# A change to a kernel

A Trainium2 kernel in Tile for eight cores. Each change is traced through the code before it is run; then its result is given, and at the end why.

## The reference

~~~python
import numpy as np
import jax
import jax.numpy as jnp
def _softmax(x, axis=-1):
    return jax.nn.softmax(x, axis=axis)
def _gelu(x):
    return jax.nn.gelu(x, approximate=True)
def _silu(x):
    return jax.nn.silu(x)
def _sigmoid(x):
    return jax.nn.sigmoid(x)
def _layernorm(x, axis=-1, eps=1e-05):
    m = jnp.mean(x, axis=axis, keepdims=True)
    v = jnp.var(x, axis=axis, keepdims=True)
    return (x - m) / jnp.sqrt(v + eps)
def _scatter_add(tgt, idx, src, axis=0):
    return tgt.at[idx].add(src)
def _segment_sum(src, seg, n):
    return jax.ops.segment_sum(src, seg, n)
kernel_name = 'mk_rec_standalone_d1_rec_r8_a2f685'
def setup_float32(seed: int=0):
    np.random.seed(seed)
    _w = jnp.asarray
    def _rec_inputs():
        import jax
        import jax.numpy as jnp
        _rk = jax.random.key(0)
        r_entity_idxs = jax.random.bernoulli(jax.random.fold_in(_rk, 1), 0.5, (1024, 12500)).astype(jnp.float32)
        return r_entity_idxs
    r_entity_idxs = _rec_inputs()
    def _L0_rec_setup():
        import jax, jax.numpy as jnp
        import numpy as np
        BATCH = 256
        N_ENTITIES = 12500
        LATENT = 128
        key = jax.random.key(0)
        k1, k2 = jax.random.split(key)
        entity_idxs = jax.random.randint(k1, (BATCH, N_ENTITIES), 0, 2).astype(jnp.float32)
        W = jax.random.normal(k2, (LATENT, N_ENTITIES), dtype=jnp.float32) * (1.0 / np.sqrt(N_ENTITIES))
        return {'entity_idxs': entity_idxs, 'W': W}
    _L0_rec_all = _L0_rec_setup()
    _L0_rec_in = {k: v for k, v in _L0_rec_all.items() if k in ('W',)}
    del _L0_rec_all
    return {'r_entity_idxs': r_entity_idxs, 'L0_rec_W': _L0_rec_in['W']}
def reference_float32(r_entity_idxs, L0_rec_W):
    import jax
    import jax.numpy as jnp
    def _L0_rec_ref(entity_idxs, W):
        import jax, jax.numpy as jnp
        import numpy as np
        BATCH = 256
        N_ENTITIES = 12500
        LATENT = 128
        entities = jnp.einsum('be,le->bl', entity_idxs, W)
        s = jnp.sum(entity_idxs, axis=1)
        s_safe = jnp.where(s != 0, s, 1.0)
        scale = jnp.where(s != 0, 1.0 / s_safe, 1.0)
        return entities * scale[:, None]
    y = _L0_rec_ref(r_entity_idxs, L0_rec_W)
    return y
_drawn_inputs = setup_float32
def setup_float32(seed=0):
    import zlib
    import numpy as np
    out = dict(_drawn_inputs(seed))
    spreads = {}
    factors = {}
    for name, (base, spread) in spreads.items():
        noise = np.random.default_rng([zlib.crc32(name.encode()), seed]).standard_normal(out[name].shape)
        drawn = base * np.exp(spread * noise) if base else spread * noise
        out[name] = jnp.asarray(drawn.astype(out[name].dtype))
    for name, factor in factors.items():
        out[name] = (out[name] * factor).astype(out[name].dtype)
    return out
def setup_inputs():
    return {k: jnp.asarray(v).astype(jnp.bfloat16) for k, v in setup_float32(0).items()}
def reference(**inputs):
    out = reference_float32(**{k: v.astype(jnp.float32) for k, v in inputs.items()})
    return jax.tree.map(lambda v: v.astype(jnp.bfloat16), out)
~~~

## The kernel

This version passes the check below.

~~~python
import concourse.bass as bass
from concourse import mybir
from concourse.libnrt import ArmIdentity
from concourse.masks import make_identity
from concourse.replica_groups import get_dma_mask_from_physical
BF = mybir.dt.bfloat16
F32 = mybir.dt.float32
U32 = mybir.dt.uint32
ALU = mybir.AluOpType
P = 128
E = 12500
CE = 1536
G = CE // 4
NB = 8
CB = G // 64
REM0 = 8 * CE
REM = E - REM0
LOADS = [(0, 4), (4, 8), (12, 4), (16, 4), (20, 4), (24, 4), (28, 4)]
POOL = {3: (2, 3)}
SETS = ((1, 0, 2, 4), (3, 5), (6, 7))
FIRST = (0, 4, 6)
REDUCER = {0: 7, 1: 6, 2: 3, 3: 4, 5: 5}
BLOCK = {r: k for k, r in REDUCER.items()}
OWN = [k for k in range(NB) if k not in REDUCER]
HL = 64
GROUPS = [list(range(8))]
PE_, ACT_, POOL_, SP_, DVE_ = (
    mybir.EngineType.PE,
    mybir.EngineType.Activation,
    mybir.EngineType.Pool,
    mybir.EngineType.SP,
    mybir.EngineType.DVE,
)
def input_shard_spec():
    return {}
def kernel(tc, ins, outs):
    nc = tc.nc
    x, w, out = ins["r_entity_idxs"], ins["L0_rec_W"], outs[0]
    phys_of = {a.logical: a.pa for a in (ArmIdentity(k, n=128) for k in range(128))}
    def mask(src, dst):
        return get_dma_mask_from_physical(phys_of[src].phys, phys_of[dst].phys)
    def units(dst, ranks):
        return sum(mask(dst - dst % 8 + q, dst).bit_count() for q in ranks)
    with (
        tc.tile_pool(name="sb", bufs=1) as sb,
        tc.tile_pool(name="ps", bufs=1, space=bass.MemoryType.PSUM) as ps,
        tc.manual_schedule(engines={PE_, ACT_, DVE_, POOL_, SP_}),
    ):
        ident = sb.tile([P, P], BF, name="ident")
        wst = sb.tile([P, 4, G], BF, name="wst")
        wtr = sb.tile([P, CB, P], U32, name="wtr")
        wt1 = sb.tile([P, CB, 2, 129], BF, name="wt1")
        xst = [
            sb.tile([P, n, G], BF, name=f"xst{h0}") for h0, n in LOADS
        ]
        def staged(k):
            for t, (h0, n) in zip(xst, LOADS):
                if h0 <= 4 * k < h0 + n:
                    return t[:].rearrange("p (h u) e -> p u h e", h=4)[:, k - h0 // 4]
        xtr = [sb.tile([P, CB, P], U32, name=f"xtr{k}") for k in range(NB)]
        xl = sb.tile([P, 4, 256], BF, name="xl")
        wl = sb.tile([P, 256], BF, name="wl")
        xlt = sb.tile([P, 2, 4 * P], BF, name="xlt")
        wlt = sb.tile([P, 2, 129], BF, name="wlt")
        part = [sb.tile([P, 130], BF, name=f"part{k}") for k in range(NB)]
        recv1 = sb.tile([P, 9, 130], BF, name="recv1")
        recv2 = sb.tile([P, len(OWN) - 1, 9, 130], BF, name="recv2")
        r7 = sb.tile([P, 2, 9, HL], BF, name="r7")
        gotl = sb.tile([P, 4, 130], BF, name="gotl")
        s67 = sb.tile([P, 9, 2], F32, name="s67")
        y = [sb.tile([P, len(b), P], BF, name=f"yq{q}") for q, b in enumerate(SETS)]
        y1 = sb.tile([P, P], BF, name="y1")
        gate = sb.tile([P, 2], U32, name="gate")
        small = sb.tile([P, 4, 2, 4], F32, name="small")
        part = [p[:] for p in part]
        for j, k in enumerate(OWN[:-1]):
            part[k] = recv2[:, j, 7, :]
        nc.vector.memset(wt1[:, :, :, 128:129], 1.0)
        nc.vector.memset(wlt[:, :, 128:129], 1.0)
        IH = ("i h", "h i", "h i")
        def place(k):
            return next((q, b.index(k)) for q, b in enumerate(SETS) if k in b)
        def rows(k, cols):
            q, t = place(k)
            n = len(SETS[q])
            v = x[FIRST[q] * P : (FIRST[q] + n) * P, cols]
            return v.rearrange(f"({IH[q]} t) e -> t i h e", h=4, t=n)[t]
        def load_piece(eng, r, k, j, h):
            eng.dma_start(
                out=xst[j][:, 4 * k + h - LOADS[j][0], :],
                in_=rows(k, slice(r * CE, (r + 1) * CE))[:, h, :].rearrange(
                    "i (g e) -> g i e", g=4
                ),
            )
        def load(eng, r, dst, src, groups=range(4)):
            for g in groups:
                c = r * CE + g * G
                eng.dma_start(
                    out=dst[32 * g : 32 * g + 32, :, :],
                    in_=src(slice(c, c + G)),
                )
        def load_block(eng, r, j, groups=range(4)):
            load(eng, r, xst[j][:], lambda c: rows(LOADS[j][0] // 4, c), groups)
        def load_left(eng, r):
            cols = slice(E - 256, E)
            if r < len(SETS):
                n = len(SETS[r])
                v = x[FIRST[r] * P : (FIRST[r] + n) * P, cols]
                eng.dma_start(out=xl[:, 0:n, :], in_=v.rearrange("(p t) e -> p t e", t=n))
            else:
                eng.dma_start(out=xl[0:1, 0, :], in_=x[0:1, cols])
        def pair(cols):
            return x[: 4 * P, cols].rearrange("(i s u) e -> u i s e", s=8, u=2)[0]
        for arm in tc.SwitchCoreId([SP_, POOL_], n=128):
            r = arm.logical % 8
            for h in range(LOADS[0][1]):
                load_piece(nc.gpsimd, r, 0, 0, h)
            n = P if r < len(SETS) else 1
            nc.gpsimd.dma_start(out=wl[0:n, :], in_=w[0:n, E - 256 : E])
            load(nc.sync, r, wst[:], lambda c: w[:, c].rearrange("(h i) e -> i h e", i=32))
            for j in range(1, len(LOADS) - 3):
                h0, n = LOADS[j]
                if n == 8:
                    load(nc.sync, r, xst[j][:], pair)
                else:
                    load_block(nc.sync, r, j, [g for g in range(4) if g not in POOL.get(j, ())])
                if n == 8:
                    load_left(nc.sync, r)
            for k, h in ((5, 0), (5, 1), (5, 2), (6, 1), (6, 3), (7, 0), (7, 2)):
                load_piece(nc.sync, r, k, k - 1, h)
        make_identity(nc, ident[:])
        def turn(dst, src, c0, c1):
            nc.vector.transpose(
                out=dst[:, :, c0:c1, :],
                in_=src[:, :, 64 * c0 : 64 * c1].bitcast(U32),
            )
        for c in range(0, CB, 2):
            turn(wtr[:].rearrange("p c (h i) -> p h c i", h=4), wst[:], c, c + 2)
            nc.scalar.copy(
                out=wt1[:, c : c + 2, :, 0:128].rearrange("p c t l -> p c l t"),
                in_=wtr[:, c : c + 2, :].bitcast(BF).rearrange("p c (l t) -> p c l t", t=2),
            )
        def keep_busy(acc, n):
            for _ in range(n):
                nc.tensor.matmul(
                    acc[:],
                    lhsT=wtr[:, CB - 1, 0:64].bitcast(BF),
                    rhs=wtr[:, CB - 2 : CB, :].bitcast(BF).rearrange("p c e -> p (c e)"),
                    start=True,
                    stop=True,
                )
        def evac(dst, acc):
            nc.scalar.copy(out=dst[:, 0:128], in_=acc[:, 0:128])
            nc.scalar.copy(out=dst.bitcast(F32)[:, 64:65], in_=acc[:, 128:129])
        def turns(k, sizes=(4,), cuts=((0, CB),)):
            t, h, dst = staged(k), 0, xtr[k][:].rearrange(f"p c ({IH[place(k)[0]]}) -> p h c i", h=4)
            for q, n in enumerate(sizes):
                for c0, c1 in cuts if q == len(sizes) - 1 else [(0, CB)]:
                    turn(dst[:, h : h + n], t[:, h : h + n, :], c0, c1)
                h += n
        def product(k, acc, l0=0, l1=129, cols=range(CB)):
            xb = xtr[k][:].bitcast(BF).rearrange("p c (b t) -> p c t b", t=2)
            for c in cols:
                for t in range(2):
                    nc.tensor.matmul(
                        acc[:, 0 : l1 - l0],
                        lhsT=xb[:, c, t, :],
                        rhs=wt1[:, c, t, l0:l1],
                        start=(c == 0 and t == 0),
                        stop=(c == CB - 1 and t == 1),
                    )
        sizes = [128, REM - 128]
        accr = ps.tile([P, 512], F32, name="accr")
        accl = ps.tile([P, 512], F32, name="accl")
        tp = accl[:].bitcast(BF).rearrange("p (q j e) -> p q j e", q=2, j=4)
        def left_turn(r):
            o, n = 256 - REM, len(SETS[r])
            wp = accr[:, 384:512].bitcast(BF).rearrange("p (q e) -> p q e", q=2)
            for q, sz in enumerate(sizes):
                c = slice(o + q * P, o + q * P + sz)
                nc.tensor.transpose(wp[0:sz, q, :], wl[:, c], ident[:])
                for t in range(n):
                    nc.tensor.transpose(tp[0:sz, q, t, :], xl[:, t, c], ident[:])
            for q, sz in enumerate(sizes):
                nc.scalar.copy(out=wlt[0:sz, q, 0:128], in_=wp[0:sz, q, :])
                nc.scalar.copy(
                    out=xlt[0:sz, q, 0 : n * P],
                    in_=tp[0:sz, q, 0:n, :].rearrange("p a e -> p (a e)"),
                )
        def left(r):
            dsts = [accr[:, 129 * i : 129 * i + 129] for i in range(3)] + [accl[:, 0:129]]
            for t, k in enumerate(SETS[r]):
                for q, sz in enumerate(sizes):
                    nc.tensor.matmul(
                        dsts[t],
                        lhsT=xlt[0:sz, q, t * P : t * P + P],
                        rhs=wlt[0:sz, q, :],
                        start=q == 0,
                        stop=q == 1,
                    )
            for t, k in enumerate(SETS[r]):
                src = dsts[t]
                if k in (6, 7):
                    nc.scalar.copy(out=s67[:, 8, k - 6 : k - 5], in_=src[:, 128:129])
                if k == 7:
                    for b in range(2):
                        nc.scalar.copy(out=r7[:, b, 8, :], in_=src[:, HL * b : HL * b + HL])
                elif k == 4:
                    evac(recv2[:, 0, 8, :], src)
                else:
                    evac(gotl[:, t, :], src)
        def fold(acc, srcs, n=P, start=False):
            for j, s in enumerate(srcs):
                nc.tensor.matmul(
                    acc[:, 0:n],
                    lhsT=ident[:],
                    rhs=s,
                    start=start and j == 0,
                    stop=j == len(srcs) - 1,
                    skip_group_check=True,
                )
        def sums(got):
            return got.bitcast(F32)[..., 64]
        def divisor(sm, parts):
            nc.vector.reduce_sum(out=sm[:, :, 0], in_=parts, axis=mybir.AxisListType.X)
            nc.vector.scalar_tensor_tensor(
                out=sm[:, :, 1],
                in0=sm[:, :, 0],
                scalar=0.0,
                in1=sm[:, :, 0],
                op0=ALU.is_equal,
                op1=ALU.add,
            )
            nc.vector.reciprocal(out=sm[:, :, 2], in_=sm[:, :, 1])
        with tc.collective(
            replica_groups=GROUPS, shared_outs=[recv1[:], recv2[:], r7[:], s67[:], y[0][:], y[1][:]], sems=7
        ) as cc:
            s1, s3a, s3b, s6near, s6far, s7a, s7b = cc.sems
            sent = [0] * 128
            def push(me, to, dst, src, sem):
                pa = phys_of[to]
                m = mask(me, to)
                sent[me] += m.bit_count()
                cc.remote_dma(
                    dst,
                    src,
                    remote_sem=sem,
                    local_sem=s6far,
                    dma_engine_mask=m,
                    pid=pa.pnc,
                    routing_id=pa.rid,
                )
            acc = [
                ps.tile([P, 512], F32, name=f"acc{k}", tag="acc", bufs=2)
                if k < 6 and k not in OWN
                else ps.tile([P, 512], F32, name=f"acc{k}")
                for k in range(NB)
            ]
            acc7 = [ps.tile([P, 512], F32, name="acc7b"), acc[NB - 1]]
            def row_block(k):
                if k:
                    turns(k, (2, 2) if k == 5 else (4,))
                else:
                    turns(k, (1, 1, 1, 1), ((0, CB // 2), (CB // 2, CB)))
                product(k, acc[k])
                evac(part[k], acc[k])
            def to_reducer(me, k):
                r = REDUCER[k]
                if me % 8 == r:
                    nc.gpsimd.tensor_copy(recv1[:, r, :], part[k])
                else:
                    push(me, me - me % 8 + r, recv1[:, me % 8, :], part[k], s1)
            def peers(r):
                return [q for q in range(8) if q != r]
            keep_busy(acc[NB - 1], 4)
            row_block(0)
            row_block(1)
            for arm in tc.SwitchCoreId([POOL_], n=128):
                for j, groups in POOL.items():
                    load_block(nc.gpsimd, arm.logical % 8, j, groups)
                for k, h in ((5, 3), (6, 0), (6, 2), (7, 1), (7, 3)):
                    if k == 6 and h == 0:
                        nc.gpsimd.tensor_copy(gate[:], xtr[1][:, 0, 0:2])
                    load_piece(nc.gpsimd, arm.logical % 8, k, k - 1, h)
            for arm in tc.SwitchCoreId([PE_, ACT_], n=128):
                if arm.logical % 8 < len(SETS):
                    left_turn(arm.logical % 8)
            row_block(2)
            for arm in tc.SwitchCoreId([PE_, ACT_], n=128):
                if arm.logical % 8 < len(SETS):
                    left(arm.logical % 8)
            row_block(3)
            row_block(4)
            row_block(5)
            turns(6, (2, 2), ((0, CB // 2), (CB // 2, CB)))
            product(6, acc[6])
            evac(part[6], acc[6])
            nc.scalar.copy(out=s67[:, 7, 0:1], in_=acc[6][:, 128:129])
            turn7, t7 = xtr[7][:].rearrange(f"p c ({IH[place(7)[0]]}) -> p h c i", h=4), staged(7)
            for h0, h1, c0, c1 in (
                (0, 2, 0, CB),
                (2, 3, 0, 2),
                (3, 4, 0, 2),
                (2, 4, 2, 4),
                (2, 4, 4, CB),
            ):
                turn(turn7[:, h0:h1], t7[:, h0:h1, :], c0, c1)
            product(7, acc7[1], HL, 129, range(2))
            product(7, acc7[0], 0, HL, range(2))
            product(7, acc7[1], HL, 129, range(2, CB))
            product(7, acc7[0], 0, HL, range(2, CB))
            nc.scalar.copy(out=s67[:, 7, 1:2], in_=acc7[1][:, HL : HL + 1])
            for b in (1, 0):
                nc.scalar.copy(out=r7[:, b, 7, :], in_=acc7[b][:, 0:HL])
            def y_of(k):
                q, t = place(k)
                return y[q][:, t, :]
            def store(eng, q):
                eng.dma_start(
                    out=out[FIRST[q] * P : (FIRST[q] + len(SETS[q])) * P, :].rearrange(
                        "(p t) l -> p t l", p=P
                    ),
                    in_=y[q][:],
                )
            for arm in tc.SwitchCoreId([PE_, ACT_, DVE_, POOL_, SP_], n=128):
                me, r = arm.logical, arm.logical % 8
                base = me - r
                if r < len(SETS):
                    for t, k in enumerate(SETS[r]):
                        if k in REDUCER:
                            push(me, base + REDUCER[k], recv1[:, 8, :], gotl[:, t, :], s1)
                        elif k == 6:
                            push(me, base, recv2[:, 1, 8, :], gotl[:, t, :], s6near)
                        elif k == 7:
                            push(me, base, s67[:, 8, :], s67[:, 8, :], s6near)
                            for b in range(2):
                                push(me, base, r7[:, b, 8, :], r7[:, b, 8, :], s6near)
                if not r:
                    nc.gpsimd.tensor_copy(gate[:].bitcast(BF)[:, 0:2], part[4][:, 0:2])
                for k in (4, 0, 1, 2, 3, 5, 6):
                    if k in REDUCER:
                        to_reducer(me, k)
                    elif r:
                        sem = s1 if k < 6 else s6far if r > 3 else s6near
                        push(me, base, recv2[:, OWN.index(k), r - 1, :], part[k], sem)
                if r:
                    sem7 = [s7b if r > 3 else s7a, s7a]
                    push(me, base, s67[:, r - 1, :], s67[:, 7, :], s6far)
                    for b in (1, 0):
                        push(me, base, r7[:, b, r - 1, :], r7[:, b, 7, :], sem7[b])
                if r in REDUCER.values():
                    cc.wait_inc(s1, units(me, peers(r) + [place(BLOCK[r])[0]]), acquire=[recv1[:]])
                    sm = small[:, 0, 0:1, :]
                    divisor(sm, sums(recv1[:].rearrange("p (n r) e -> p n r e", n=1)))
                    lo, hi = slice(0, HL), slice(HL, P)
                    fold(accr, [recv1[:, j, lo] for j in range(9)], HL, start=True)
                    nc.scalar.mul(y1[:, lo], accr[:, lo], sm[:, 0, 2:3])
                    fold(
                        acc[6], [recv1[:, j, hi] for j in range(9)], HL, start=True
                    )
                    nc.scalar.mul(y1[:, hi], acc[6][:, 0:HL], sm[:, 0, 2:3])
                    for c in (lo, hi):
                        push(me, base, y_of(BLOCK[r])[:, c], y1[:, c], (s3a, s3b)[place(BLOCK[r])[0]])
                if not r:
                    got = [recv2[:, 0, 0:7, :]]
                    cc.wait_inc(s1, units(me, peers(0)), acquire=got)
                    fold(acc[4], [recv2[:, 0, j, 0:128] for j in (8, *range(7))])
                    sm = small[:, 0, 0:1, :]
                    divisor(sm, sums(recv2[:, 0:1]))
                    nc.scalar.mul(y_of(4), acc[4][:, 0:128], sm[:, 0, 2:3])
                    got = recv2[:, 1, :, :]
                    near = [got[:, 0:3, :], got[:, 8, :], r7[:, :, 8, :], s67[:, 8, :]]
                    cc.wait_inc(s6near, units(me, [1, 2, 3, 2, 2, 2, 2]), acquire=near)
                    for b in (1, 0):
                        fold(acc7[b], [r7[:, b, 8, :]], HL)
                    fold(acc[6], [got[:, j, 0:128] for j in (8, 0, 1, 2)])
                    far = [got[:, 3:7, :], s67[:, 0:7, :]]
                    cc.wait_inc(
                        s6far,
                        units(me, [4, 5, 6, 7, *peers(0)]) + sent[me],
                        acquire=far,
                        block_collective=True,
                    )
                    fold(acc[6], [got[:, j, 0:128] for j in range(3, 7)])
                    sm = small[:, 1, :, :]
                    divisor(sm, s67[:].rearrange("p r b -> p b r"))
                    nc.vector.tensor_scalar_mul(y_of(6), acc[6][:, 0:128], sm[:, 0, 2:3])
                    for b in (1, 0):
                        if b:
                            got = [r7[:, :, 0:3, :], r7[:, 1, 3:7, :]]
                            cc.wait_inc(s7a, units(me, peers(0) + [1, 2, 3]), acquire=got)
                        else:
                            cc.wait_inc(s7b, units(me, [4, 5, 6, 7]), acquire=[r7[:, 0, 3:7, :]])
                        fold(acc7[b], [r7[:, b, j, :] for j in range(7)], HL)
                        c = slice(HL * b, HL * b + HL)
                        nc.scalar.mul(y_of(7)[:, c], acc7[b][:, 0:HL], sm[:, 1, 2:3])
                    near = [y_of(k) for k in range(3)]
                    cc.wait_inc(s3a, 2 * units(me, [3, 6, 7]), acquire=near)
                    store(nc.sync, 0)
                    cc.wait_inc(s3b, 2 * units(me, [4, 5]), acquire=[y[1][:]])
                    store(nc.gpsimd, 1)
                    store(nc.scalar, 2)
                if r:
                    cc.wait_inc(s6far, sent[me], block_collective=True)
~~~

## The check

Each version is built for the chip and then run in the instruction-level simulator with its race detector on. The run must end, and the outputs must be finite and agree with the reference within bounds. A version can fail by a data race, a semaphore race, a deadlock, NaN or inf, wrong values, a read of memory that it has not written, or a refusal by the build. The simulator fills memory that was never written with NaN and refuses most reads of bytes that still belong to an earlier tile. Tile gives a tile its slot at its first write; tiles of one tag take their slots in the order in which the code first writes them, while other ready work may be reordered; a deadlock over slots is found when the kernel is built.

## Change 1, to the kernel above

~~~diff
--- before.py
+++ after.py
@@ -19,8 +19,10 @@
 POOL = {3: (2, 3)}
 SETS = ((1, 0, 2, 4), (3, 5), (6, 7))
 FIRST = (0, 4, 6)
-REDUCER = {0: 7, 1: 6, 2: 3, 3: 4, 5: 5}
+REDUCER = {0: 7, 1: 6, 2: 4, 3: 1, 5: 5}
 BLOCK = {r: k for k, r in REDUCER.items()}
+LEFT = {0: (2, 4), 1: (1, 0), 2: (3, 5), 3: (6, 7)}
+LEFT_OF = {k: r for r, ks in LEFT.items() for k in ks}
 OWN = [k for k in range(NB) if k not in REDUCER]
 HL = 64
 GROUPS = [list(range(8))]
@@ -58,16 +60,16 @@
                 if h0 <= 4 * k < h0 + n:
                     return t[:].rearrange("p (h u) e -> p u h e", h=4)[:, k - h0 // 4]
         xtr = [sb.tile([P, CB, P], U32, name=f"xtr{k}") for k in range(NB)]
-        xl = sb.tile([P, 4, 256], BF, name="xl")
+        xl = sb.tile([P, 2, 256], BF, name="xl")
         wl = sb.tile([P, 256], BF, name="wl")
-        xlt = sb.tile([P, 2, 4 * P], BF, name="xlt")
+        xlt = sb.tile([P, 2, 2 * P], BF, name="xlt")
         wlt = sb.tile([P, 2, 129], BF, name="wlt")
         part = [sb.tile([P, 130], BF, name=f"part{k}") for k in range(NB)]
         recv1 = sb.tile([P, 9, 130], BF, name="recv1")
         recv2 = sb.tile([P, len(OWN) - 1, 9, 130], BF, name="recv2")
         r7 = sb.tile([P, 2, 9, HL], BF, name="r7")
-        gotl = sb.tile([P, 4, 130], BF, name="gotl")
-        s67 = sb.tile([P, 9, 2], F32, name="s67")
+        gotl = sb.tile([P, 2, 130], BF, name="gotl")
+        s7 = sb.tile([P, 9], F32, name="s7")
         y = [sb.tile([P, len(b), P], BF, name=f"yq{q}") for q, b in enumerate(SETS)]
         y1 = sb.tile([P, P], BF, name="y1")
         gate = sb.tile([P, 2], U32, name="gate")
@@ -103,10 +105,11 @@
             load(eng, r, xst[j][:], lambda c: rows(LOADS[j][0] // 4, c), groups)
         def load_left(eng, r):
             cols = slice(E - 256, E)
-            if r < len(SETS):
-                n = len(SETS[r])
-                v = x[FIRST[r] * P : (FIRST[r] + n) * P, cols]
-                eng.dma_start(out=xl[:, 0:n, :], in_=v.rearrange("(p t) e -> p t e", t=n))
+            if r in LEFT:
+                q, t = place(LEFT[r][0])
+                n = len(SETS[q])
+                v = x[FIRST[q] * P : (FIRST[q] + n) * P, cols].rearrange("(p t) e -> p t e", t=n)
+                eng.dma_start(out=xl[:], in_=v[:, t : t + 2, :])
             else:
                 eng.dma_start(out=xl[0:1, 0, :], in_=x[0:1, cols])
         def pair(cols):
@@ -115,7 +118,7 @@
             r = arm.logical % 8
             for h in range(LOADS[0][1]):
                 load_piece(nc.gpsimd, r, 0, 0, h)
-            n = P if r < len(SETS) else 1
+            n = P if r in LEFT else 1
             nc.gpsimd.dma_start(out=wl[0:n, :], in_=w[0:n, E - 256 : E])
             load(nc.sync, r, wst[:], lambda c: w[:, c].rearrange("(h i) e -> i h e", i=32))
             for j in range(1, len(LOADS) - 3):
@@ -173,23 +176,22 @@
         accr = ps.tile([P, 512], F32, name="accr")
         accl = ps.tile([P, 512], F32, name="accl")
         tp = accl[:].bitcast(BF).rearrange("p (q j e) -> p q j e", q=2, j=4)
-        def left_turn(r):
-            o, n = 256 - REM, len(SETS[r])
+        def left_turn():
+            o = 256 - REM
             wp = accr[:, 384:512].bitcast(BF).rearrange("p (q e) -> p q e", q=2)
             for q, sz in enumerate(sizes):
                 c = slice(o + q * P, o + q * P + sz)
                 nc.tensor.transpose(wp[0:sz, q, :], wl[:, c], ident[:])
-                for t in range(n):
+                for t in range(2):
                     nc.tensor.transpose(tp[0:sz, q, t, :], xl[:, t, c], ident[:])
             for q, sz in enumerate(sizes):
                 nc.scalar.copy(out=wlt[0:sz, q, 0:128], in_=wp[0:sz, q, :])
                 nc.scalar.copy(
-                    out=xlt[0:sz, q, 0 : n * P],
-                    in_=tp[0:sz, q, 0:n, :].rearrange("p a e -> p (a e)"),
+                    out=xlt[0:sz, q, :], in_=tp[0:sz, q, 0:2, :].rearrange("p a e -> p (a e)")
                 )
         def left(r):
-            dsts = [accr[:, 129 * i : 129 * i + 129] for i in range(3)] + [accl[:, 0:129]]
-            for t, k in enumerate(SETS[r]):
+            dsts = [accr[:, 129 * i : 129 * i + 129] for i in range(2)]
+            for t, k in enumerate(LEFT[r]):
                 for q, sz in enumerate(sizes):
                     nc.tensor.matmul(
                         dsts[t],
@@ -198,11 +200,10 @@
                         start=q == 0,
                         stop=q == 1,
                     )
-            for t, k in enumerate(SETS[r]):
+            for t, k in enumerate(LEFT[r]):
                 src = dsts[t]
-                if k in (6, 7):
-                    nc.scalar.copy(out=s67[:, 8, k - 6 : k - 5], in_=src[:, 128:129])
                 if k == 7:
+                    nc.scalar.copy(out=s7[:, 8:9], in_=src[:, 128:129])
                     for b in range(2):
                         nc.scalar.copy(out=r7[:, b, 8, :], in_=src[:, HL * b : HL * b + HL])
                 elif k == 4:
@@ -233,7 +234,7 @@
             )
             nc.vector.reciprocal(out=sm[:, :, 2], in_=sm[:, :, 1])
         with tc.collective(
-            replica_groups=GROUPS, shared_outs=[recv1[:], recv2[:], r7[:], s67[:], y[0][:], y[1][:]], sems=7
+            replica_groups=GROUPS, shared_outs=[recv1[:], recv2[:], r7[:], s7[:], y[0][:], y[1][:]], sems=7
         ) as cc:
             s1, s3a, s3b, s6near, s6far, s7a, s7b = cc.sems
             sent = [0] * 128
@@ -250,10 +251,9 @@
                     pid=pa.pnc,
                     routing_id=pa.rid,
                 )
+            turns_of = [ps.tile([P, 512], F32, name=f"acct{j}") for j in range(2)]
             acc = [
-                ps.tile([P, 512], F32, name=f"acc{k}", tag="acc", bufs=2)
-                if k < 6 and k not in OWN
-                else ps.tile([P, 512], F32, name=f"acc{k}")
+                ps.tile([P, 512], F32, name=f"acc{k}") if k in OWN else turns_of[k % 2 if k < 5 else 0]
                 for k in range(NB)
             ]
             acc7 = [ps.tile([P, 512], F32, name="acc7b"), acc[NB - 1]]
@@ -282,20 +282,10 @@
                     if k == 6 and h == 0:
                         nc.gpsimd.tensor_copy(gate[:], xtr[1][:, 0, 0:2])
                     load_piece(nc.gpsimd, arm.logical % 8, k, k - 1, h)
-            for arm in tc.SwitchCoreId([PE_, ACT_], n=128):
-                if arm.logical % 8 < len(SETS):
-                    left_turn(arm.logical % 8)
-            row_block(2)
-            for arm in tc.SwitchCoreId([PE_, ACT_], n=128):
-                if arm.logical % 8 < len(SETS):
-                    left(arm.logical % 8)
-            row_block(3)
-            row_block(4)
-            row_block(5)
+            for k in (2, 3, 4):
+                turns(k)
+            turns(5, (2, 2))
             turns(6, (2, 2), ((0, CB // 2), (CB // 2, CB)))
-            product(6, acc[6])
-            evac(part[6], acc[6])
-            nc.scalar.copy(out=s67[:, 7, 0:1], in_=acc[6][:, 128:129])
             turn7, t7 = xtr[7][:].rearrange(f"p c ({IH[place(7)[0]]}) -> p h c i", h=4), staged(7)
             for h0, h1, c0, c1 in (
                 (0, 2, 0, CB),
@@ -305,13 +295,12 @@
                 (2, 4, 4, CB),
             ):
                 turn(turn7[:, h0:h1], t7[:, h0:h1, :], c0, c1)
-            product(7, acc7[1], HL, 129, range(2))
-            product(7, acc7[0], 0, HL, range(2))
-            product(7, acc7[1], HL, 129, range(2, CB))
-            product(7, acc7[0], 0, HL, range(2, CB))
-            nc.scalar.copy(out=s67[:, 7, 1:2], in_=acc7[1][:, HL : HL + 1])
-            for b in (1, 0):
-                nc.scalar.copy(out=r7[:, b, 7, :], in_=acc7[b][:, 0:HL])
+            def last_block():
+                product(7, acc7[1], HL, 129, range(2))
+                product(7, acc7[0], 0, HL, range(2))
+                product(7, acc7[1], HL, 129, range(2, CB))
+                product(7, acc7[0], 0, HL, range(2, CB))
+                nc.scalar.copy(out=s7[:, 7:8], in_=acc7[1][:, HL : HL + 1])
             def y_of(k):
                 q, t = place(k)
                 return y[q][:, t, :]
@@ -325,14 +314,25 @@
             for arm in tc.SwitchCoreId([PE_, ACT_, DVE_, POOL_, SP_], n=128):
                 me, r = arm.logical, arm.logical % 8
                 base = me - r
-                if r < len(SETS):
-                    for t, k in enumerate(SETS[r]):
+                if r in LEFT:
+                    left_turn()
+                for k in (2, 3, 4, 5, 6):
+                    product(k, acc[k])
+                    evac(part[k], acc[k])
+                    if k == 2 and r in LEFT:
+                        left(r)
+                if r:
+                    last_block()
+                    for b in (1, 0):
+                        nc.scalar.copy(out=r7[:, b, 7, :], in_=acc7[b][:, 0:HL])
+                if r in LEFT:
+                    for t, k in enumerate(LEFT[r]):
                         if k in REDUCER:
                             push(me, base + REDUCER[k], recv1[:, 8, :], gotl[:, t, :], s1)
                         elif k == 6:
                             push(me, base, recv2[:, 1, 8, :], gotl[:, t, :], s6near)
                         elif k == 7:
-                            push(me, base, s67[:, 8, :], s67[:, 8, :], s6near)
+                            push(me, base, s7[:, 8:9], s7[:, 8:9], s6near)
                             for b in range(2):
                                 push(me, base, r7[:, b, 8, :], r7[:, b, 8, :], s6near)
                 if not r:
@@ -344,12 +344,11 @@
                         sem = s1 if k < 6 else s6far if r > 3 else s6near
                         push(me, base, recv2[:, OWN.index(k), r - 1, :], part[k], sem)
                 if r:
-                    sem7 = [s7b if r > 3 else s7a, s7a]
-                    push(me, base, s67[:, r - 1, :], s67[:, 7, :], s6far)
+                    push(me, base, s7[:, r - 1 : r], s7[:, 7:8], s7a)
                     for b in (1, 0):
-                        push(me, base, r7[:, b, r - 1, :], r7[:, b, 7, :], sem7[b])
+                        push(me, base, r7[:, b, r - 1, :], r7[:, b, 7, :], s7a if b else s7b)
                 if r in REDUCER.values():
-                    cc.wait_inc(s1, units(me, peers(r) + [place(BLOCK[r])[0]]), acquire=[recv1[:]])
+                    cc.wait_inc(s1, units(me, peers(r) + [LEFT_OF[BLOCK[r]]]), acquire=[recv1[:]])
                     sm = small[:, 0, 0:1, :]
                     divisor(sm, sums(recv1[:].rearrange("p (n r) e -> p n r e", n=1)))
                     lo, hi = slice(0, HL), slice(HL, P)
@@ -369,35 +368,34 @@
                     divisor(sm, sums(recv2[:, 0:1]))
                     nc.scalar.mul(y_of(4), acc[4][:, 0:128], sm[:, 0, 2:3])
                     got = recv2[:, 1, :, :]
-                    near = [got[:, 0:3, :], got[:, 8, :], r7[:, :, 8, :], s67[:, 8, :]]
-                    cc.wait_inc(s6near, units(me, [1, 2, 3, 2, 2, 2, 2]), acquire=near)
+                    last_block()
+                    near = [got[:, 0:3, :], got[:, 8, :], r7[:, :, 8, :], s7[:, 8:9]]
+                    cc.wait_inc(s6near, units(me, [1, 2, 3, 3, 3, 3, 3]), acquire=near)
                     for b in (1, 0):
                         fold(acc7[b], [r7[:, b, 8, :]], HL)
                     fold(acc[6], [got[:, j, 0:128] for j in (8, 0, 1, 2)])
-                    far = [got[:, 3:7, :], s67[:, 0:7, :]]
                     cc.wait_inc(
                         s6far,
-                        units(me, [4, 5, 6, 7, *peers(0)]) + sent[me],
-                        acquire=far,
+                        units(me, [4, 5, 6, 7]) + sent[me],
+                        acquire=[got[:, 3:7, :]],
                         block_collective=True,
                     )
                     fold(acc[6], [got[:, j, 0:128] for j in range(3, 7)])
-                    sm = small[:, 1, :, :]
-                    divisor(sm, s67[:].rearrange("p r b -> p b r"))
-                    nc.vector.tensor_scalar_mul(y_of(6), acc[6][:, 0:128], sm[:, 0, 2:3])
-                    for b in (1, 0):
-                        if b:
-                            got = [r7[:, :, 0:3, :], r7[:, 1, 3:7, :]]
-                            cc.wait_inc(s7a, units(me, peers(0) + [1, 2, 3]), acquire=got)
-                        else:
-                            cc.wait_inc(s7b, units(me, [4, 5, 6, 7]), acquire=[r7[:, 0, 3:7, :]])
-                        fold(acc7[b], [r7[:, b, j, :] for j in range(7)], HL)
-                        c = slice(HL * b, HL * b + HL)
-                        nc.scalar.mul(y_of(7)[:, c], acc7[b][:, 0:HL], sm[:, 1, 2:3])
+                    sm = small[:, 1, 0:1, :]
+                    divisor(sm, sums(recv2[:, 1:2]))
+                    nc.scalar.mul(y_of(6), acc[6][:, 0:128], sm[:, 0, 2:3])
+                    cc.wait_inc(s7a, 2 * units(me, peers(0)), acquire=[r7[:, 1, 0:7, :], s7[:, 0:7]])
+                    fold(acc7[1], [r7[:, 1, j, :] for j in range(7)], HL)
+                    sm = small[:, 2, 0:1, :]
+                    divisor(sm, s7[:].rearrange("p (n r) -> p n r", n=1))
+                    nc.vector.tensor_scalar_mul(y_of(7)[:, HL:P], acc7[1][:, 0:HL], sm[:, 0, 2:3])
+                    cc.wait_inc(s7b, units(me, peers(0)), acquire=[r7[:, 0, 0:7, :]])
+                    fold(acc7[0], [r7[:, 0, j, :] for j in range(7)], HL)
+                    nc.scalar.mul(y_of(7)[:, 0:HL], acc7[0][:, 0:HL], sm[:, 0, 2:3])
                     near = [y_of(k) for k in range(3)]
-                    cc.wait_inc(s3a, 2 * units(me, [3, 6, 7]), acquire=near)
+                    cc.wait_inc(s3a, 2 * units(me, [4, 6, 7]), acquire=near)
                     store(nc.sync, 0)
-                    cc.wait_inc(s3b, 2 * units(me, [4, 5]), acquire=[y[1][:]])
+                    cc.wait_inc(s3b, 2 * units(me, [1, 5]), acquire=[y[1][:]])
                     store(nc.gpsimd, 1)
                     store(nc.scalar, 2)
                 if r:
~~~

### Trace

1. The hunks in order, without judgement.
- Tables: `REDUCER` becomes {0:7, 1:6, 2:4, 3:1, 5:5}; new `LEFT` and `LEFT_OF`.
- Tiles: `xl`, `xlt` and `gotl` shrink to two blocks; `s67` [P,9,2] becomes `s7` [P,9].
- `load_left` and the `wl` load serve ranks 0 to 3.
- `left_turn` and `left` handle two blocks, both products in `accr`.
- `shared_outs`: `s67` becomes `s7`.
- PSUM: the rotating tag `acc` (bufs=2) is replaced by fixed tiles `acct0` and `acct1`.
- Turns 2 to 7 are hoisted; products 2 to 7 move into the final arms; rank 0 delays `last_block`.
- Leftover pushes follow `LEFT`; s7 sums move from `s6far` to `s7a`; r7 half 1 uses `s7a`, half 0 uses `s7b`.
- Rank 0's divisors and waits are rewritten.

2. Are there still enough PSUM banks? `accr`, `accl`, `acct0`, `acct1`, `acc4`, `acc6`, `acc7`, `acc7b` make eight tiles of 512 fp32, one 2 KiB bank each. The PSUM page of the Trainium skill gives eight banks per partition, so the space is exactly filled. No tag rotates now, so no slot is waited for. SBUF shrinks.

3. Shared accumulators: k=0→acct0, 1→acct1, 2→acct0, 3→acct1, 5→acct0. Can product 2 overwrite block 0 before it is read? `evac(part[0], acc[0])` is traced before `product(2, acc[2])` on the same tile object, so this is a tracked write-after-read. Product 5 likewise follows `evac(part[2], ...)`. Each product opens with `start=(c == 0 and t == 0)`, which clears the bank's bits.

4. Leftover load. `place(2)` is (0,2), so rank 0 takes `v[:, 2:4, :]`, blocks 2 and 4. Rank 1: `place(1)`=(0,0), slice 0:2, blocks 1 then 0. Rank 2: (1,0), blocks 3, 5. Rank 3: (2,0), blocks 6, 7. Each order equals `LEFT[r]`. The shape [128,2,256] equals `xl[:]`. `wl` is loaded on all partitions for rank 3 too, through `n = P if r in LEFT`.

5. Leftover arithmetic. REM is 212, sizes are 128 and 84, offset 44. `tp[0:sz, q, 0:2, :]` gives 256 columns, equal to `xlt[0:sz, q, :]`. `dsts` are accr columns 0:129 and 129:258; `wp` sits at 384:512 of the same bank. Does the second group's `start` harm the first? The t=0 group has finished both q matmuls before t=1 starts, and only bits are cleared, not data. `wlt` is copied out of `wp` before the matmul that needs it.

6. Rank 1 is now both a leftover rank and a reducer, which no rank was before. Its `accr` holds leftover products and is later folded with `start=True`. Both reads, `evac(gotl[:, t, :], src)`, are traced inside `left(r)` ahead of that fold, so the fold follows them through the tile's dependencies. `acc[6]` on rank 1 is evacuated to `part[6]` before its fold too.

7. Leftover destinations. Rank 0: 2→rank 4, and 4 is local in `recv2[:, 0, 8, :]`. Rank 1: 1→6, 0→7. Rank 2: 3→1, 5→5. Rank 3: 6 and 7→rank 0. No rank pushes a leftover to itself.
Reducer waits: `peers(r) + [LEFT_OF[BLOCK[r]]]`. For rank 1: BLOCK 3, LEFT_OF 2, seven peers plus rank 2, which is what is sent. Rank 4: block 2, leftover rank 0. Rank 7: block 0, leftover rank 1. All nine slots of `recv1` are filled, the own one by `nc.gpsimd.tensor_copy(recv1[:, r, :], part[k])`.

8. `s6near` on rank 0: part 6 from 1, 2, 3; from rank 3 also recv2 slot 8, s7 slot 8 and two r7 slots. That is 1,2,3,3,3,3,3, the waited list. `s6far`: part 6 from 4 to 7, plus `sent[me]` local completions. Rank 0's sends are the block 2 leftover and its five parts, all traced before the wait, and none come later.

9. `s7a`: each of seven peers sends the sum and half 1, waited as `2 * units(me, peers(0))`. `s7b`: one half 0 per peer, waited as `units(me, peers(0))`. Each semaphore has one wait for its complete total, so no partial set of increments can satisfy it; this meets the DMA page's rule that an intermediate count proves nothing.

10. `s3a`: reducers 4, 6, 7 push blocks 2, 1, 0 in two halves, waited as twice [4,6,7]. `s3b`: reducers 1 and 5 push blocks 3 and 5, waited as twice [1,5]. `place(BLOCK[r])[0]` picks 0 for blocks 0 to 2 and 1 for 3 and 5.

11. Block 6's divisor now reads `sums(recv2[:, 1:2])`, shape [P,1,9]. Who writes the fp32 word of each slot? Peers send all 130 columns of `part[6]`; slot 7 is local `part[6]`, written by `evac` including the word at 64; slot 8 comes from rank 3's `gotl`, also through `evac`. Acquired: 0:3 and 8 under `s6near`, 3:7 under `s6far`. Closed.

12. Block 7's divisor reads `s7` slots 0 to 8: 0:7 acquired with `s7a`, 8 with `s6near`, 7 written by `nc.scalar.copy(out=s7[:, 7:8], ...)` in `last_block`, which rank 0 does call. `small[:, 2, 0:1, :]` is within the four entries. Rank 0 no longer writes `r7[:, b, 7, :]`; does anything read it there? Folds take slots 8 and range(7), and rank 0's own share remains in `acc7`. Nothing reads it.

13. Rank 0's accumulators. `last_block` begins each acc7 bank with start, before the slot 8 folds. Those folds add to columns 0:64, already marked by the products. The count column 64 of `acc7[1]` is copied and never folded. `acc[4]` and `acc[6]` keep their own partial sums with bits set, because no other `start` touches those banks on rank 0.

14. Can the delayed block deadlock? Rank 0 sits behind `s1`, which needs block 4 from its peers. Peers issue those pushes before any wait of theirs. Rank 0 issues its five reducer pushes before its `s1` wait, so reducers 1, 4, 5, 6, 7 can finish, and they need nothing later from rank 0. No cycle.

15. Hoisted turns: `turns(5, (2, 2))`, block 6's cuts and block 7's list match the former ones; all loads into `xst` precede them, and each xtr is a separate tile. The POOL gate reads `xtr[1]`, turned by `row_block(1)` earlier.

16. Operands and names: `tensor_scalar_mul` on VectorE has one PSUM input and an SBUF output; `nc.scalar.mul` reads PSUM legally. The 4-byte-wide push `s7[:, 7:8]` stays element-aligned. No use of `s67`, `sem7` or `far` remains. Whether the builder limits the size of an arm is not visible.

17. Weighing: every count matches its pushes, and no unfilled slot was found. The riskiest new access is rank 0's divisor over all of `s7`, closed by `acquire=[r7[:, 1, 0:7, :], s7[:, 0:7]]` together with the slot 8 acquire and the local slot 7 copy. What remains is builder behaviour with the larger arms. The forecast is a pass.

Verdict before the run: it passes the check (chance of passing: 83 in 100).

### Result

The version passed the check.

## Why change 1 passed

A near version deadlocked:

~~~text
concourse.bass_interp.DeadlockException: Deadlock detected!
Tile acc5_3623 (needed by I-4746, InstMatmult from kernel.py::168) is waiting for a slot of tag 'acc' of pool 'ps' (bufs=2); all of that tag's slots are held by acc2_3620, acc3_3621.
If the tiles on a line above must be live at the same time, raise bufs= for their tag or give some of them another tag.
Core 0, ins I-4747, InstMatmult from kernel.py::168 deadlocked waiting for instruction I-4746, InstMatmult from kernel.py::168 to start in instruction I-4747
Core 0, ins I-4748, InstMatmult from kernel.py::168 deadlocked waiting for instruction I-4747, InstMatmult from kernel.py::168 to start in instruction I-4748
[cut]
~~~

From that version to this one:

~~~diff
--- before.py
+++ after.py
@@ -252,8 +252,7 @@
                     routing_id=pa.rid,
                 )
+            turns_of = [ps.tile([P, 512], F32, name=f"acct{j}") for j in range(2)]
             acc = [
-                ps.tile([P, 512], F32, name=f"acc{k}", tag="acc", bufs=2)
-                if k < 6 and k not in OWN
-                else ps.tile([P, 512], F32, name=f"acc{k}")
+                ps.tile([P, 512], F32, name=f"acc{k}") if k in OWN else turns_of[k % 2 if k < 5 else 0]
                 for k in range(NB)
             ]
~~~

The place most likely to break is the PSUM accumulators of blocks 2, 3 and 5, because their products and `evac` calls now stand inside `for arm in tc.SwitchCoreId([PE_, ACT_, DVE_, POOL_, SP_], n=128)`. The near version kept `tag="acc", bufs=2` for blocks 0, 1, 2, 3 and 5. Its message says `acc5_3623` waits for a slot while `acc2_3620` and `acc3_3621` hold both.

A slot is freed only after every access to its tile. `acc[2]` and `acc[3]` are made once but accessed in every arm, so their last accesses are likely in the last arm, while the first arm already needs `acc[5]`. The message gives the holders but not which accesses keep them. `acc[0]` and `acc[1]`, used only in straight-line `row_block` calls, are not among the holders.

`else turns_of[k % 2 if k < 5 else 0]` removes the rotation. `acct0` serves blocks 0, 2 and 5, and `acct1` serves 1 and 3. Reuse is then an ordinary dependency inside an arm: `evac(part[2], acc[2])` precedes `product(5, acc[5])`. With `accr`, `accl`, `acc4`, `acc6`, `acc7` and `acc7b` that makes eight tiles for the eight banks the PSUM page gives. The kernel before the change could rotate because `row_block(2)`, `row_block(3)` and `row_block(5)` stood outside the arms.

On a chip. No chip run of this version is shown, and a pass in the simulator leaves that open.

The trace in hindsight. The forecast was right. Steps 2 and 3 decided it: "No tag rotates now, so no slot is waited for", followed by the order of `evac` and the next product on the shared tile `acct0`. They did not say why rotation would have failed, namely that the tiles are used in every arm; the named riskiest access was `s7` instead.

The recounts agree: eight banks; five entries of 3 in the `s6near` list; six sends by rank 0; two pushes per peer on `s7a` and one on `s7b`.

The pass settles, for the simulator, step 16's open doubt about the size of an arm, and the delayed `last_block` of step 14. Step 6's "through the tile's dependencies" rests on the builder's tracking.

To carry over. When products into tiles of a rotating tag move inside per-core arms, check whether a tile made outside the arms is used in all of them and a later tile of that tag needs its slot within the first arm; fixed tiles reused in order avoid that slot wait if they fit the eight PSUM banks.
